# A change to a kernel

A Trainium2 kernel in raw Bass. Each change is traced through the code before it is run; then its result is given, and at the end why.

## The inputs

From the reference program:

~~~python
kernel_name = 'mk_decoder_postln_d2_seqx_r8_5334b3'
~~~

The reference program's inputs, by name, type and shape:

~~~text
x: float32 [16, 128, 256]
ctx_2048: float32 [16, 128, 256]
L0_attn_W: float32 [512, 256]
L0_attn_b: float32 [512]
L0_xattn_ssm_kernel: float32 [16, 256]
L0_xattn_D: float32 [16]
L0_ffn_select_weight: float32 [8, 256, 8]
L0_ffn_select_mean_diff: float32 [8, 256]
L0_ffn_imp_center: float32 [8]
L0_ffn_imp_slope: float32 [8]
L0_ffn_lora_update: float32 [8, 256, 8]
L0_ffn_lora_degen: float32 [8, 256, 8]
L0_ffn_bias_w: float32 [8, 256]
L0_ffn_debias_w: float32 [8, 256]
L1_attn_Wq: float32 [256, 256]
L1_attn_Wk: float32 [64, 256]
L1_attn_Wv: float32 [64, 256]
L1_attn_Wo: float32 [256, 256]
L1_xattn_ln_w: float32 [256]
L1_xattn_ln_b: float32 [256]
L1_xattn_wq: float32 [2048, 256]
L1_xattn_wq_scale: float32 []
L1_xattn_q_in_scale: float32 [256]
L1_xattn_wqx: float32 [2048, 256]
L1_xattn_wqx_scale: float32 []
L1_xattn_qx_in_scale: float32 [256]
L1_xattn_wk: float32 [1024, 256]
L1_xattn_wk_scale: float32 []
L1_xattn_k_in_scale: float32 [256]
L1_xattn_wv: float32 [1024, 256]
L1_xattn_wv_scale: float32 []
L1_xattn_v_in_scale: float32 [256]
L1_xattn_w_kv_x: float32 [2048, 256]
L1_xattn_qln_w: float32 [128]
L1_xattn_qln_b: float32 [128]
L1_xattn_kln_w: float32 [128]
L1_xattn_kln_b: float32 [128]
L1_xattn_qxln_w: float32 [128]
L1_xattn_qxln_b: float32 [128]
L1_xattn_kxln_w: float32 [128]
L1_xattn_kxln_b: float32 [128]
L1_xattn_wproj: float32 [256, 4096]
L1_xattn_proj_w_scale: float32 []
L1_xattn_proj_in_scale: float32 []
L1_xattn_proj_smooth: float32 [4096]
L1_ffn_w_gate: float32 [256, 8]
L1_ffn_w1: float32 [8, 256, 512]
L1_ffn_w3: float32 [8, 256, 512]
L1_ffn_w2: float32 [8, 512, 256]
~~~

## The kernel

This version passes the check below. Parts that the changes do not touch are left out, as marked.

~~~python
import numpy as np
import concourse.bass as bass
from concourse import mybir
from contextlib import ExitStack
F32, F32R, BF16 = mybir.dt.float32, mybir.dt.float32r, mybir.dt.bfloat16
I32, U16 = mybir.dt.int32, mybir.dt.uint16
ACT = mybir.ActivationFunctionType
ALU = mybir.AluOpType
AX = mybir.AxisListType
B, S, C = 16, 128, 256
P = 128
CB = C // P
TOK = B * S
# ... lines 14 to 22 left out
HQ, HKV, HD = 16, 4, 16
G, D = 8, 128
UW = 4 * D
PAIRS = G // 2
# ... lines 27 to 31 left out
E, I = 8, 512
IB = I // P
SOFTCAP = 30.0
PIECE = 2
UP_PIECES = 2 * E // PIECE
ROWS = 32
WARM_UNITS, WARM_PRODUCTS, WARM_AT_END, BY_PE = 4, (3, 4), 15, (0, 2, 3, 7)
# ... lines 39 to 49 left out
class Links:
    def __init__(self, eng, sem):
        self.eng, self.sem, self.base, self.n, self.i, self.per = eng, sem, 0, 0, None, 0
# ... lines 53 to 57 left out
    def __call__(self, ins):
# ... lines 59 to 61 left out
        self.eng.wait_ge(self.sem, at if self.i is None else self.i * self.per + at)
# ... lines 63 to 94 left out
        def sem(name):
            held.append(nc.alloc_semaphore(name=name))
            return held[-1]
# ... lines 98 to 151 left out
class RowNorm:
# ... lines 153 to 156 left out
        self.spread, self.rstd, self.shift, self.fall = (sbuf(ctx, f"{tag}_{n}", [P, B], F32) for n in (
            "spread", "rstd", "shift", "fall"))
# ... lines 159 to 182 left out
    def deviations(self, pool, power, tg):
# ... lines 184 to 187 left out
        pool.tensor_tensor(self.rstd[:, g], self.spread[:, g], power[:, g], ALU.pow).then_inc(self.rstds, 1)
    def fallen_by_act(self, act, tg):
        g = self.group(tg)
        act.wait_ge(self.means, 4 * tg + 4)
        act.activation(self.fall[:, g], self.mean_var[:, g, 0], ACT.Copy, scale=-1.0).then_inc(self.falls, 1)
# ... lines 193 to 196 left out
    def shifted_by_pool(self, pool, tg):
# ... lines 198 to 200 left out
        pool.tensor_tensor(self.shift[:, g], self.fall[:, g], self.rstd[:, g], ALU.mult).then_inc(self.shifts, 1)
# ... lines 202 to 206 left out
    def normed_by_dve(self, dve, tg):
        for b in self.dve_rows(tg):
            dve.tensor_scalar(self.X[:, b, :], self.tile(b), self.mean_var[:, b, 0:1], self.rstd[:, b:b + 1],
                              ALU.subtract, ALU.mult).then_inc(self.by_dve, 1)
    def normed_by_act(self, act, tg):
        act.wait_ge(self.shifts, tg + 1)
        for b in self.act_rows(tg):
            act.activation(self.X[:, b, :], self.tile(b), ACT.Identity, bias=self.shift[:, b:b + 1],
                           scale=self.rstd[:, b:b + 1]).then_inc(self.by_act, 1)
# ... lines 216 to 233 left out
class Centring:
# ... lines 235 to 240 left out
    def load(self, sp, io):
        for w in range(2 * PAIRS):
            cross, p = divmod(w, PAIRS)
            sp.dma_start(self.raw[:, w, :, :], io["wcross" if cross else "wself"][2 * p:2 * p + 2, :, :].rearrange(
                "g (k p) n -> p (g k) n", p=P)).then_inc(self.loaded[w], 16)
    def folds(self, act, col, cols):
        for j, (si, sw) in enumerate((("sq", "wsq"), ("sk", "wsk"), ("sv", "wsv"), ("sqx", "wsqx"))):
            act.activation(self.fold[:, j, :], cols(si), ACT.Copy, scale=col(sw)).then_inc(self.folded, 1)
        act.wait_ge(self.folded, 4)
    def weight(self, act, io, w):
        heads = [(i, h) for i in range(PIECES) for h in range(4 if i < CB else 2)]
        cross, raw, total = w // PAIRS, self.raw, self.total
        act.wait_ge(self.loaded[w], 16)
        for i, h in heads:
# ... lines 255 to 257 left out
            act.activation(x, x, ACT.Copy, scale=scale, accum_out=total[:, w % 2, i, h:h + 1]).then_inc(self.summed, 1)
        for i in range(CB, PIECES):
            if not cross:
                x = raw[:, w, i, 2 * D:UW]
                act.activation(x, x, ACT.Copy, scale=self.fold[:, 2, i % CB:i % CB + 1]).then_inc(self.shifted, 1)
        act.wait_ge(self.summed, len(heads) * (w + 1))
        act.activation(total[:, w % 2, 0:CB, :], total[:, w % 2, 0:CB, :], ACT.Copy, scale=-1.0 / D).then_inc(self.means, 1)
# ... lines 265 to 272 left out
def front_layer(routed, nc, io, sem, sbuf, X, XT, small, ident, ps, col, cols):
    UNITS, RING, AHEAD = 2 * CH, 8, 3
    ctx = ExitStack()
    with ctx:
# ... lines 277 to 295 left out
        s_kv, s_conv, s_prod, s_red, s_add, s_added = (sem("b_" + n) for n in ("kv", "conv", "prod", "red", "add", "added"))
# ... lines 297 to 305 left out
        with nc.Block() as block:
# ... lines 307 to 319 left out
            def _(pe):
# ... lines 321 to 332 left out
                def convolve(n):
                    t, (lo, hi) = tz[:, n % CH, :], conv_banks(n)
                    pe.wait_ge(s_kv, n + 1)
# ... lines 336 to 442 left out
            def _(pool):
# ... lines 444 to 461 left out
                def products(n):
# ... lines 463 to 470 left out
                    ins.then_inc(s_kv, 1)
# ... lines 472 to 616 left out
class RoutedWeights:
# ... lines 618 to 648 left out
    def combine(self, dve):
# ... lines 650 to 654 left out
        dve.tensor_tensor(pairs(pr[:, :, 0:SEL]), pairs(wf[:, :, 0:SEL]),
                          m.unsqueeze(3).to_broadcast([P, CB, NE0, NS0]), ALU.mult).then_inc(self.multiplied, 1)
        dve.tensor_tensor(pairs(pr[:, :, SEL:SEL + UPD]), pairs(wf[:, :, SEL:SEL + UPD]),
                          self.deb[:, :, :].unsqueeze(3).to_broadcast([P, CB, NE0, NS0]), ALU.mult).then_inc(self.multiplied, 1)
# ... lines 659 to 672 left out
def routed_layer(weights, causal, nc, io, sem, sbuf, X, XT, small, ident, ps, col, cols):
    ctx = ExitStack()
    with ctx:
# ... lines 676 to 690 left out
        fall, spread, power, rstd, shift = (sbuf(ctx, "c_" + n, [P, B], F32) for n in ("fall", "spread", "power", "rstd", "shift"))
        s_sq = sem("c_sq")
        d_pad = sem("c_dpad")
        s_mm, s_z, s_ex, s_mk, s_t, s_te, s_o, s_x, s_link = (
            sem("c_" + n) for n in ("mm", "z", "ex", "mk", "t", "te", "o", "x", "link"))
        s_row, s_mean, s_small, s_rstd, s_shift, s_by_act, s_by_dve, s_turned, s_kept, s_last = (
            sem("c_" + n) for n in ("row", "mean", "small", "rstd", "shift", "by_act", "by_dve", "turned", "kept", "last"))
# ... lines 698 to 703 left out
        with nc.Block() as block:
# ... lines 705 to 713 left out
            def _(pool):
                pool.memset(power[:, :], -0.5).then_inc(s_small, 1)
                causal.fill(pool)
                for g in range(GROUPS):
# ... lines 718 to 721 left out
                    pool.tensor_tensor(rstd[:, group(g)], spread[:, group(g)], power[:, group(g)], ALU.pow).then_inc(s_rstd, 1)
                    pool.wait_ge(s_rstd, g + 1)
                    pool.tensor_tensor(shift[:, group(g)], fall[:, group(g)], rstd[:, group(g)], ALU.mult).then_inc(s_shift, 1)
            @block.tensor
            def _(pe):
# ... lines 727 to 754 left out
                for b in range(B):
# ... lines 756 to 760 left out
                    if b % 2:
                        mm.then_inc(s_o, 1)
# ... lines 763 to 773 left out
            def _(act):
# ... lines 775 to 778 left out
                for q in range(B // 4):
                    act.wait_ge(s_t, q + 1)
                    act.activation(mkt[:, 4 * q:4 * q + 4, :],
                                   ps[q][0:UPD + NE0, :].rearrange("p (b s) -> p b s", b=4), ACT.Copy).then_inc(s_te, 1)
                def normed(g):
                    act.wait_ge(s_shift, g + 1)
                    for b in by_act(g):
                        act.activation(X[:, b, :], X[:, b, :], ACT.Identity, bias=shift[:, b:b + 1],
                                       scale=rstd[:, b:b + 1]).then_inc(s_by_act, 1)
# ... lines 788 to 802 left out
            def _(dve):
# ... lines 804 to 843 left out
                def residual(b):
                    dve.wait_ge(s_o, b // 2 + 1)
# ... lines 846 to 861 left out
                for b in by_dve(GROUPS - 1):
                    dve.tensor_scalar(X[:, b, :], X[:, b, :], mean_var[:, b, 0:1], rstd[:, b:b + 1],
                                      ALU.subtract, ALU.mult).then_inc(s_by_dve, 1)
# ... lines 865 to 867 left out
class CausalWeights:
# ... lines 869 to 887 left out
    def pack(self, act):
        act.wait_ge(self.loaded, self.LOADS)
        for k in range(CB):
            for r in range(2):
                wide = self.wide_q[:, k, :].rearrange("p (t r h s) -> p r t h s", t=2, r=2, h=HKV)[:, r, :, :, 0:HD]
                act.activation(self.wq[:, k, :].rearrange("p (t h r d) -> p r t h d", t=2, h=HKV, r=2)[:, r, :, :, :],
                               wide, ACT.Copy).then_inc(self.packed, 1)
        for r in range(2):
            act.activation(self.wk[:, :, :].rearrange("p k (h r d) -> p r k h d", h=HKV, r=2)[:, r, :, :, :],
                           self.wide_k[:, :, :].rearrange("p k (h s) -> p k h s", h=HKV)[:, :, :, 0:HD],
                           ACT.Copy).then_inc(self.packed, 1)
# ... lines 899 to 909 left out
        self.b, self.n, self.par = b, b, b % 2
def causal_layer(held_weights, row_stats, quant, nc, io, sem, sbuf, X, XT, small, ident, ps, col, cols):
    ctx = ExitStack()
    with ctx:
# ... lines 914 to 925 left out
        pt = sbuf(ctx, "pt_", [P, HKV, 2, 2, P], F32)
# ... lines 927 to 932 left out
        first, second = (sbuf(ctx, "d_" + n, [P, B], F32) for n in ("first", "second"))
# ... lines 934 to 942 left out
        KEYS, VALUES = C, C + P
# ... lines 944 to 952 left out
        with nc.Block() as block:
# ... lines 954 to 990 left out
            def _(pe):
# ... lines 992 to 1053 left out
                def out(u):
# ... lines 1055 to 1057 left out
                    mm.then_inc(s_o, 1)
# ... lines 1059 to 1061 left out
            def _(act):
                act.wait_ge(own.zeroed, 3)
                def values(u):
# ... lines 1065 to 1068 left out
                    act.activation(v[:, u.b % 3, :, 0:P].rearrange("p r (h s) -> p r h s", h=HKV)[:, :, :, 0:HD],
                                   bP[:, VALUES:VALUES + HKV * HD].rearrange("p (h d) -> p h d", h=HKV).unsqueeze(1)
                                   .to_broadcast([P, 2, HKV, HD]), ACT.Copy).then_inc(s_v, 1)
# ... lines 1072 to 1086 left out
                def rows_scaled(u):
# ... lines 1088 to 1091 left out
                    act.activation(lnx[:, u.par, :], X[:, u.b, :], ACT.Copy, scale=second[:, u.b:u.b + 1]).then_inc(s_lnx, 1)
                batches([(values, 1), (rows_scaled, 5), (high, 1), (exps, 2)])
            @block.vector
            def _(dve):
# ... lines 1096 to 1106 left out
                def keys(u):
# ... lines 1108 to 1110 left out
                    dve.tensor_tensor(kd[:, u.par, :, :], bP[:, KEYS:KEYS + P].unsqueeze(1).to_broadcast([P, 2, P]),
                                      side1[:, :].unsqueeze(2).to_broadcast([P, 2, P]), ALU.mult).then_inc(s_k, 1)
# ... lines 1113 to 1125 left out
                def turned(h):
                    def stage(u):
# ... lines 1128 to 1131 left out
                        dve.tensor_copy(pt[:, h, :, :, :].rearrange("p t r s -> p (t r s)"), bT[n % 2][:, :]).then_inc(s_cp, 1)
# ... lines 1133 to 1143 left out
                def row_normed(u):
                    dve.wait_ge(s_first, u.b + 1)
                    dve.tensor_scalar(X[:, u.b, :], X[:, u.b, :], mean_var[:, u.b, 0:1], first[:, u.b:u.b + 1],
                                      ALU.subtract, ALU.mult).then_inc(s_normed, 1)
                def context(u):
                    dve.wait_ge(s_c, u.b + 1)
                    if u.b >= 2:
                        dve.wait_ge(s_o, u.b - 1)
                    dve.tensor_copy(cxt[:, u.par, :, :].rearrange("p t s -> p (t s)"), bF[:, 0:C]).then_inc(s_cc, 1)
                def residual(u):
                    dve.wait_ge(s_o, u.b + 1)
# ... lines 1155 to 1158 left out
                batches([(row_moments, 4), (row_normed, 5), (maximum(0), 2), (turned(2), 3), (maximum(1), 2), (turned(3), 3), (maximum(2), 2), (reciprocal(0), 2),
                         (maximum(3), 2), (keys, 0), (queries, 0), (turned_row, 6), (reciprocal(1), 2), (context, 3), (turned(0), 2), (reciprocal(2), 2),
                         (residual, 3), (statistics, 3), (turned(1), 2), (reciprocal(3), 2)])
                dve.wait_ge(s_cp, len(turns))
class Weights:
    def __init__(self, tag, quant, first, io, sem, sbuf, ctx):
        self.quant, self.first, self.io = quant, first, io
        self.st = sbuf(ctx, tag + "st", [P, PIECES, UW], F32)
# ... lines 1167 to 1169 left out
    def count(self, w, i, pieces=PIECES):
        return (w - self.first) * pieces + i + 1
# ... lines 1172 to 1175 left out
    def load(self, sp, w):
        if w > self.first:
            sp.wait_ge(self.s_lo, self.count(w - 1, PIECES - 1))
        sp.dma_start(self.st[:, :, :], self.io["centred"][w, :, :, :]).then_inc(self.d_w, 16)
    def load_rows(self, sp, w):
        if w > self.first:
            sp.wait_ge(self.s_plo, self.count(w - 1, 1, 2))
        cross, p = divmod(w, PAIRS)
        sp.dma_start(self.rows[:, :, :, :].rearrange("p g h n -> p (g h) n"),
                     self.io["wproj"][cross, 4 * p:4 * p + 4, :, :].rearrange("h p n -> p h n")).then_inc(self.d_p, 16)
    def high(self, act, w, i):
        act.wait_ge(self.d_w, 16 * (w - self.first) + 16)
        act.activation(self.quant.whi[:, w % 2, i // CB, i % CB, :], self.raw(w, i), ACT.Copy).then_inc(self.s_hi, 1)
    def low(self, pool, w, i):
        pool.wait_ge(self.s_hi, self.count(w, i))
        pool.tensor_tensor(self.quant.wlo[:, w % 2, i // CB, i % CB, :], self.raw(w, i),
                           self.quant.whi[:, w % 2, i // CB, i % CB, :].bitcast(F32), ALU.subtract).then_inc(self.s_lo, 1)
    def rows_high(self, act, w, i):
        act.wait_ge(self.d_p, 16 * (w - self.first) + 16)
        act.activation(self.quant.phi[:, w % 2, i, :, :], self.raw_rows(w, i), ACT.Copy).then_inc(self.s_phi, 1)
    def rows_low(self, pool, w, i):
        pool.wait_ge(self.s_phi, self.count(w, i, 2))
        pool.tensor_tensor(self.quant.plo[:, w % 2, i, :, :], self.raw_rows(w, i),
                           self.quant.phi[:, w % 2, i, :, :].bitcast(F32), ALU.subtract).then_inc(self.s_plo, 1)
class Quant:
    def __init__(self, ctx, sbuf):
        self.whi = sbuf(ctx, "whi", [P, 2, 2, CB, UW], F32R)
        self.wlo = sbuf(ctx, "wlo", [P, 2, 2, CB, UW], F32R)
# ... lines 1204 to 1209 left out
    def constants(self, dve, col, cols):
# ... lines 1211 to 1214 left out
        for h, names in enumerate((("qw", "qb", "kw", "kb"), ("qxw", "qxb", "kxw", "kxb"))):
            for j, name in enumerate(names):
                k = (float(D) ** -0.5 if j < 2 else 1.0) * (1.0 if j % 2 else float(D) ** 0.5)
                ins = dve.tensor_scalar(self.aff[:, h, j:j + 1], col(name), k, None, ALU.mult)
        return ins
def quant_layer(columns_ctx, rows_ctx, row_stats, quant, rows_stored, w2_stored, nc, io, sem, sbuf, **args):
    args = dict(nc=nc, io=io, sem=sem, sbuf=sbuf, **args)
    ctx = ExitStack()
    with ctx:
        xq = sbuf(ctx, "xq", [P, 3, CB, TOK], F32R)
        with ExitStack() as inner:
            round_codes(inner, xq, quant, **args)
        columns_ctx.close()
        xcross = sbuf(rows_ctx, "xcross", [P, CB, TOK], F32R, side="right")
        attention(xq, xcross, row_stats, quant, rows_stored, w2_stored, **args)
def round_codes(ctx, xq, quant, nc, io, sem, sbuf, X, XT, small, ident, ps, col, cols):
# ... lines 1231 to 1234 left out
    halves = [slice(h * HALF, (h + 1) * HALF) for h in range(2)]
# ... lines 1236 to 1242 left out
    def code(n, q):
        return xq[:, n // CB, n % CB, q * W512:(q + 1) * W512]
    def bank(n, q):
        return ps[(n * TILES + q) % 8][:, :]
    with nc.Block() as block:
# ... lines 1248 to 1256 left out
        def _(pe):
            for _ in range(3):
                pe.matmul(ps[7][:, 0:2 * P], ident[:, :], ident[:, :].unsqueeze(1).to_broadcast([P, 2, P]), start=True, stop=True)
            pe.wait_ge(s_signs, 4)
            for n in range(N):
                for q in range(TILES):
# ... lines 1263 to 1267 left out
                    at = slice(q * W512, (q + 1) * W512)
# ... lines 1269 to 1272 left out
        def _(act):
            def scaled(n):
                if n >= 3:
                    act.wait_ge(s_z, (n - 2) * TILES)
                for h in (halves if n == 0 else [slice(0, TOK)]):
                    act.activation(y[:, n % 3, h], XT[:, n % CB, h], ACT.Copy,
# ... lines 1279 to 1281 left out
            for n in range(N):
                if n + 2 < N:
                    scaled(n + 2)
                for q in range(BY_ACT):
                    act.wait_ge(s_z, n * TILES + q + 1)
                    act.activation(code(n, q), bank(n, q), ACT.Copy).then_inc(s_acted, 1)
# ... lines 1288 to 1326 left out
class Pair:
    def __init__(self, n):
        self.n, self.w, self.b = n, n // B, n % B
        self.cross, self.p = divmod(self.w, PAIRS)
        self.slot, self.par, self.place = self.w % 2, n % 2, n % 4
# ... lines 1332 to 1338 left out
def attention(xq, xcross, row_stats, quant, rows_stored, w2_stored, nc, io, sem, sbuf, X, XT, small, ident, ps, col, cols):
    ctx = ExitStack()
    QW = 2 * D
    HEADS = 4
    UNITS = 2 * PAIRS * B
    SELF = PAIRS * B
    KEYS, VALUES, CROSS = 1, 2, 3
# ... lines 1346 to 1348 left out
    with ctx:
        weights = Weights("aw_", quant, 1, io, sem, sbuf, ctx)
        raw = sbuf(ctx, "raw_context", [P, 4, CB, S], F32)
        w2_low = sbuf(ctx, "w2_rest", [P, 2 * I], F32R)
        w2_high = sbuf(ctx, "w2_top", [P, 2 * I], F32R)
        d_w2, s_w2_high, s_w2_low = (sem("u_w2_" + n) for n in ("loaded", "high", "low"))
        stat = sbuf(ctx, "stat", [P, 2, 18], F32)
        var = sbuf(ctx, "var", [P, 2, 6], F32)
        half = sbuf(ctx, "half", [P, 6], F32)
        deps = sbuf(ctx, "deps", [P, 6], F32)
        rstd = sbuf(ctx, "rstd", [P, 2, 8], F32)
        spare = sbuf(ctx, "spare", [P, 8 * UW], F32)
        qn = spare[:, 0:2 * UW].rearrange("p (i h d) -> p i h d", i=2, h=HEADS)
# ... lines 1362 to 1367 stand in the diff
        rec = sbuf(ctx, "rec_", [P, 2, HEADS], F32)
        y = sbuf(ctx, "y", [P, 2, HEADS * S], BF16)
        m = sbuf(ctx, "m", [P, 2, HEADS * S], BF16)
        t = sbuf(ctx, "t", [P, 2, HEADS * S], BF16)
        z = sbuf(ctx, "z", [P, 2, HEADS * S], F32R)
        mean_var = sbuf(ctx, "row_mean_var", [P, B, 2], F32)
        spread = sbuf(ctx, "row_spread", [P, B], F32)
        scale, fall, shift = (sbuf(ctx, "row_" + n, [P, B], F32) for n in ("scale", "fall", "shift"))
        s_fall, s_shift, s_last_normed = sem("u_fall"), sem("u_shift"), sem("u_last_normed")
# ... lines 1377 to 1380 left out
        names = ("cst", "chi", "clo", "q", "kv", "stat", "var", "rstd", "qn", "kvn", "tq", "tk", "qt", "kt", "sc", "neg",
                 "ex", "rec", "pn", "tp", "pt", "o", "y", "yc", "p2", "m", "t", "z", "w", "x")
        (s_cst, s_chi, s_clo, s_q, s_kv, s_stat, s_var, s_rstd, s_qn, s_kvn, s_tq, s_tk, s_qt, s_kt, s_sc, s_neg,
         s_ex, s_rec, s_pn, s_tp, s_pt, s_o, s_y, s_yc, s_p2, s_m, s_t, s_z, s_w, s_x) = (sem(f"u_{n}") for n in names)
        bQ, bKV, bTQ, bTK, bS, bR, bO, bW = ps
        def columns(j, b):
            return (xcross[:, :, :] if j == CROSS else xq[:, j, :, :])[:, :, b * S:(b + 1) * S]
# ... lines 1388 to 1396 left out
        def late_place(i):
            q, k = divmod(i, CB)
            return k, slice(q * W512, (q + 1) * W512)
        def context(u, after):
            b = u.n - (SELF - B) - after
            return b if 0 <= b < B else None
        def w2_half(u):
            return slice(0, I) if u.b == 3 else slice(I, 2 * I) if u.b == 13 else None
        def piece(u, first, every, count):
            i, off = divmod(u.b - first, every)
            return i if u.w + 1 < 2 * PAIRS and off == 0 and 0 <= i < count else None
        with nc.Block() as block:
            @block.sync
            def _(sp):
                def load_weights(u):
                    if piece(u, 1, 1, 1) is not None:
# ... lines 1413 to 1427 left out
                def load_context(u):
                    b = context(u, -2)
                    if b is None:
# ... lines 1431 to 1435 left out
                    sp.dma_start(raw[:, b % 4, :, :], io["ctxT"].rearrange("(k p) n -> p k n", p=P)[
                        :, :, b * S:(b + 1) * S]).then_inc(d_c[b % 4], 16)
                def store_rows(u):
# ... lines 1439 to 1441 left out
                    for name in ("rows_x", "sums"):
                        sp.dma_start(io[name][u.b * S:(u.b + 1) * S, :], X[:, u.b, :]).then_inc(rows_stored, 16)
                in_steps([(load_w2, 0), (load_weights, 0), (load_context, 0), (store_w2, 0), (store_rows, 7)])
            @block.tensor
            def _(pe):
                pe.wait_ge(s_cst, 3)
                def queries(u):
# ... lines 1449 to 1452 left out
                    if u.n == SELF:
                        pe.wait_ge(s_late_z, LATE)
                    x = columns(CROSS if u.cross else 0, u.b)
# ... lines 1456 to 1459 left out
                def keys_values(u):
                    if u.n >= 1:
                        pe.wait_ge(s_kvn, u.n)
                    if u.w and u.b == 0:
                        pe.wait_ge(weights.s_lo, weights.count(u.w, PIECES - 1))
                    if u.cross:
# ... lines 1466 to 1468 left out
                        for k in range(CB):
                            pe.matmul(bKV[:, :], hi[:, k, :], whi[:, u.slot, 1, k, :], start=(k == 0), stop=False)
                            pe.matmul(bKV[:, :], hi[:, k, :], wlo[:, u.slot, 1, k, :], start=False, stop=False)
                            mm = pe.matmul(bKV[:, :], lo[:, k, :], whi[:, u.slot, 1, k, :], start=False, stop=(k == CB - 1))
                    else:
                        for a, e, j in ((0, QW, KEYS), (QW, UW, VALUES)):
                            x = columns(j, u.b)
                            for k in range(CB):
                                pe.matmul(bKV[:, a:e], x[:, k, :], whi[:, u.slot, 1, k, a:e], start=(k == 0), stop=False)
                                mm = pe.matmul(bKV[:, a:e], x[:, k, :], wlo[:, u.slot, 1, k, a:e], start=False,
                                               stop=(k == CB - 1))
                    mm.then_inc(s_kv, 1)
                def turn_q(u):
# ... lines 1482 to 1484 left out
                    for h in range(HEADS):
                        mm = pe.transpose(bTQ[:, h * S:(h + 1) * S], qn[:, u.par, h, :], ident[:, :])
                    mm.then_inc(s_tq, 1)
                def turn_k(u):
                    pe.wait_ge(s_kvn, u.n + 1)
                    if u.n >= 1:
                        pe.wait_ge(s_kt, u.n)
                    for h in range(2):
                        mm = pe.transpose(bTK[:, h * S:(h + 1) * S], kvn[:, u.place, h, :], ident[:, :])
                    mm.then_inc(s_tk, 1)
                def scores(u):
                    pe.wait_ge(s_qt, u.n + 1)
                    pe.wait_ge(s_kt, u.n + 1)
                    if u.n >= 1:
                        pe.wait_ge(s_ex, u.n)
                    for h in range(HEADS):
                        mm = pe.matmul(bS[:, h * S:(h + 1) * S], qkt[:, u.par, h, :], qkt[:, u.par, HEADS + h // 2, :],
                                       start=True, stop=True)
                    mm.then_inc(s_sc, 1)
                def turn_p(u):
# ... lines 1505 to 1510 stand in the diff
                def values(u):
# ... lines 1512 to 1517 stand in the diff
                    mm.then_inc(s_o, 1)
                def products_of_rows(u):
                    pe.wait_ge(s_z, u.n + 1)
                    if u.n >= 1:
                        pe.wait_ge(s_x, u.n)
                    if u.w and u.b == 0:
                        pe.wait_ge(weights.s_plo, weights.count(u.w, 1, 2))
                    for h in range(HEADS):
                        for part in (phi, plo):
                            mm = pe.matmul(bW[:, 0:C], z[:, u.par, h * S:(h + 1) * S], part[:, u.slot, h // 2, h % 2, :],
                                           start=(h == 0 and part is phi), stop=(h == HEADS - 1 and part is plo))
# ... lines 1529 to 1549 left out
            def _(act):
                def late_scaled(u):
                    i = late(u, 0)
                    if i is None:
# ... lines 1554 to 1557 left out
                    act.activation(late_y[i % 2], XT[:, k, at], ACT.Copy, scale=quant.inv[:, CROSS, k:k + 1]
                                   ).then_inc(s_late_y, 1)
                def context_high(u):
                    b = context(u, 3)
                    if b is None:
                        return
                    act.wait_ge(d_c[b % 4], 16 * (b // 4) + 16)
                    act.wait_ge(s_kv, SELF - B + b + 1)
                    act.activation(columns(CHI, b), raw[:, b % 4, :, :], ACT.Copy).then_inc(s_chi, 1)
                def prepare(u):
                    i = piece(u, 5, 2, PIECES)
                    if i is not None:
                        if u.w:
                            act.wait_ge(s_kv, u.w * B)
                        weights.high(act, u.w + 1, i)
                    i = piece(u, 10, 2, 2)
                    if i is not None:
# ... lines 1575 to 1578 left out
                    if part is not None:
                        act.wait_ge(d_w2, 16 * u.w + 16)
                        act.activation(w2_high[:, part], w2_low[:, part].bitcast(F32), ACT.Copy).then_inc(s_w2_high, 1)
                def turned_q(u):
# ... lines 1583 to 1585 left out
                    a = aff[:, u.cross, :]
                    act.activation(qkt[:, u.par, 0:HEADS, :], bTQ[:, :].rearrange("p (h s) -> p h s", h=HEADS),
                                   ACT.Identity, bias=a[:, 1:2], scale=a[:, 0:1]).then_inc(s_qt, 1)
                def turned_k(u):
# ... lines 1590 to 1592 left out
                    a = aff[:, u.cross, :]
                    act.activation(qkt[:, u.par, HEADS:HEADS + 2, :], bTK[:, 0:2 * S].rearrange("p (h s) -> p h s", h=2),
                                   ACT.Identity, bias=a[:, 3:4], scale=a[:, 2:3]).then_inc(s_kt, 1)
                def exps(u):
                    act.wait_ge(s_neg, u.n + 1)
                    if u.n >= 2:
                        act.wait_ge(s_tp, u.n - 1)
                    for h in range(HEADS):
                        ins = act.activation(pr[:, u.par, h, :], bS[:, h * S:(h + 1) * S], ACT.Exp,
                                             bias=neg[:, u.par, h:h + 1], accum_out=tot[:, u.par, h:h + 1])
                    ins.then_inc(s_ex, 1)
                def turned_p(u):
# ... lines 1605 to 1611 stand in the diff
                        act.wait_ge(s_t, u.n - 1)
                    for h in range(HEADS):
                        head = HEADS * u.w + h
                        ins = act.activation(y[:, u.par, h * S:(h + 1) * S], bO[:, h * S:(h + 1) * S], ACT.Copy,
                                             scale=invsm[:, head:head + 1])
                    ins.then_inc(s_y, 1)
                def row_normed(u):
                    if u.last and u.b < B - 1:
                        act.wait_ge(s_shift, u.b + 1)
# ... lines 1621 to 1627 stand in the diff
                pool.memset(half[:, :], -0.5).then_inc(s_cst, 1)
                pool.memset(rstd[:, :, :], 1.0).then_inc(s_cst, 1)
                pool.memset(deps[:, :], D * LN_EPS).then_inc(s_cst, 1)
                pool.wait_ge(s_cst, 3)
                def late_rounded(u):
                    i = late_end(u)
                    if i is None:
                        return
                    k, at = late_place(i)
                    pool.wait_ge(s_late_t, i + 1)
                    pool.tensor_tensor(xcross[:, k, at], late_y[i % 2], late_m[i % 2], ALU.subtract).then_inc(s_late_z, 1)
                def context_low(u):
                    b = context(u, 4)
                    if b is None:
                        return
                    pool.wait_ge(s_chi, b + 1)
                    pool.tensor_tensor(columns(CLO, b), raw[:, b % 4, :, :], columns(CHI, b).bitcast(F32),
                                       ALU.subtract).then_inc(s_clo, 1)
                def prepare(u):
                    i = piece(u, 5, 2, PIECES)
                    if i is not None:
                        if u.w:
                            pool.wait_ge(s_kv, u.w * B)
                        weights.low(pool, u.w + 1, i)
                    i = piece(u, 10, 2, 2)
                    if i is not None:
# ... lines 1654 to 1657 left out
                    if part is not None:
                        pool.wait_ge(s_w2_high, 2 * u.w + 1 + (part.start > 0))
                        pool.tensor_tensor(w2_low[:, part], w2_low[:, part].bitcast(F32), w2_high[:, part].bitcast(F32),
                                           ALU.subtract).then_inc(s_w2_low, 1)
                def deviation(u):
                    pool.wait_ge(s_stat, u.n + 1)
# ... lines 1664 to 1666 left out
                    if u.n >= 2:
                        pool.wait_ge(s_qn, u.n - 1)
                        pool.wait_ge(s_kvn, u.n - 1)
                    pool.tensor_tensor(rstd[:, u.par, 0:6], v, half[:, :], ALU.pow).then_inc(s_rstd, 1)
                def normalise(u):
                    pool.wait_ge(s_rec, u.n + 1)
                    pool.tensor_tensor(pr[:, u.par, :, :], pr[:, u.par, :, :],
                                       rec[:, u.par, :].unsqueeze(2).to_broadcast([P, HEADS, S]), ALU.mult).then_inc(s_pn, 1)
                def rounded(u):
# ... lines 1676 to 1678 left out
                    pool.tensor_tensor(z[:, u.par, :], t[:, u.par, :], m[:, u.par, :], ALU.subtract).then_inc(s_z, 1)
                def row_deviation(u):
                    if not u.last:
                        return
                    b = slice(u.b, u.b + 1)
# ... lines 1684 to 1695 left out
            def _(dve):
                dve.wait_ge(s_cst, 3)
                def late_clamp(u):
                    i = late(u, 0)
                    if i is not None:
# ... lines 1701 to 1703 left out
                def late_power(u):
                    i = late(u, 1)
                    if i is not None:
# ... lines 1707 to 1709 left out
                def late_magic(u):
                    i = late(u, 2)
                    if i is not None:
# ... lines 1713 to 1715 left out
                def late_rounding(u):
                    i = late(u, 3)
                    if i is not None:
                        dve.wait_ge(s_late_m, i + 1)
                        dve.tensor_tensor(late_y[i % 2], late_y[i % 2], late_m[i % 2], ALU.add).then_inc(s_late_t, 1)
                def query_statistics(u):
# ... lines 1722 to 1724 left out
                    for h in range(2):
                        two = bQ[:, h * QW:(h + 1) * QW].rearrange("p (h d) -> p d h", h=2)
                        dve.bn_stats(stat[:, u.par, 6 * h:6 * h + 6], two)
                def key_statistics(u):
                    dve.wait_ge(s_kv, u.n + 1)
                    two = bKV[:, 0:QW].rearrange("p (h d) -> p d h", h=2)
                    dve.bn_stats(stat[:, u.par, 12:18], two).then_inc(s_stat, 1)
                def apply_q(u):
                    dve.wait_ge(s_rstd, u.n + 1)
                    if u.n >= 2:
                        dve.wait_ge(s_tq, u.n - 1)
                    dve.tensor_tensor(qn[:, u.par, :, :], bQ[:, :].rearrange("p (h d) -> p h d", h=HEADS),
                                      rstd[:, u.par, 0:4].unsqueeze(2).to_broadcast([P, HEADS, D]), ALU.mult).then_inc(s_qn, 1)
                def apply_kv(u):
# ... lines 1739 to 1746 stand in the diff
                        dve.wait_ge(s_ex, u.n - 1)
                    dve.tensor_reduce(neg[:, u.par, :], bS[:, :].rearrange("p (h s) -> p h s", h=HEADS),
                                      AX.X, ALU.max, negate=True).then_inc(s_neg, 1)
                def reciprocals(u):
                    dve.wait_ge(s_ex, u.n + 1)
                    if u.n >= 2:
                        dve.wait_ge(s_pn, u.n - 1)
                    dve.reciprocal(rec[:, u.par, :], tot[:, u.par, :]).then_inc(s_rec, 1)
# ... lines 1755 to 1769 left out
                def residual(u):
                    dve.wait_ge(s_w, u.n + 1)
                    dve.scalar_tensor_tensor(X[:, u.b, :], bW[:, 0:C], pscale[:, 0:1], X[:, u.b, :], ALU.mult, ALU.add
                                             ).then_inc(s_x, 1)
                    if u.last:
                        dve.wait_ge(s_x, u.n + 1)
                        dve.bn_stats(row_stats[:, u.b, :], X[:, u.b, :]).then_inc(s_row, 1)
                def row_moments(u):
                    if u.last:
                        dve.wait_ge(s_row, u.b + 1)
# ... lines 1780 to 1786 stand in the diff
                                  ).then_inc(s_last_normed, 1)
                dve.wait_ge(s_last_normed, 1)
class Experts:
    def __init__(self, ctx, sbuf, nc, stored, w2_stored):
        self.gate = sbuf(ctx, "moe_gate", [P, CB, ROWS], F32)
        self.low = sbuf(ctx, "w_low", [P, 2, E, 2 * I], F32R)
        self.high = sbuf(ctx, "w_high", [P, 2, E, 2 * I], F32R)
        self.w2 = sbuf(ctx, "w2", [P, E, 2 * I], F32R)
# ... lines 1795 to 1799 left out
    def place(self, q):
        e, i = divmod(q, 2)
        return i, slice(e * PIECE, (e + 1) * PIECE)
    def load_up(self, sp, io, pieces):
        for q in pieces:
            i, e = self.place(q)
            sp.dma_start(self.low[:, i, e, :].bitcast(F32).rearrange("p e (k n) -> p e k n", k=CB),
                         io[("w1", "w3")[i]][e].rearrange("e (k p) n -> p e k n", p=P)).then_inc(self.up_loaded[q], 16)
    def load_w2(self, sp, io):
        sp.wait_ge(self.w2_stored, 16 * 2 * E)
        for half in range(2):
            e = slice(half * E // 2, (half + 1) * E // 2)
            sp.dma_start(self.w2[:, e, :].bitcast(F32), io["w2_high"][e].rearrange("e p n -> p e n")).then_inc(self.w2_loaded, 16)
    def split_high(self, act, q):
        i, e = self.place(q)
        act.wait_ge(self.up_loaded[q], 16)
        act.activation(self.high[:, i, e, :], self.low[:, i, e, :].bitcast(F32), ACT.Copy).then_inc(self.s_hi, 1)
    def split_low(self, dve, q):
        i, e = self.place(q)
        dve.wait_ge(self.s_hi, q + 1)
        dve.tensor_tensor(self.low[:, i, e, :], self.low[:, i, e, :].bitcast(F32),
                          self.high[:, i, e, :].bitcast(F32), ALU.subtract).then_inc(self.s_lo, 1)
def gate_layer(experts, nc, io, sem, sbuf, X, small, ident, ps, col, cols):
    ctx = ExitStack()
    with ctx:
# ... lines 1825 to 1831 left out
        with nc.Block() as block:
            @block.sync
            def _(sp):
                sp.dma_start(gate[:, :, 0:E], io["w_gate"].rearrange("(k p) n -> p k n", p=P)).then_inc(d_gate, 16)
                experts.load_up(sp, io, range(0, UP_PIECES // 2))
                for name in ("rows_x", "sums"):
                    sp.dma_start(io[name][(B - 1) * S:B * S, :], X[:, B - 1, :]).then_inc(experts.stored, 16)
# ... lines 1839 to 1862 left out
            def _(act):
                for tg in range(NTG):
                    act.wait_ge(s_turned, tg * 2 + 1)
                    act.activation(XT[:, 0, tg * W512:(tg + 1) * W512], ps[tg * 2][:, :], ACT.Copy).then_inc(s_left, 1)
# ... lines 1867 to 1877 left out
def moe_layer(experts, nc, io, sem, sbuf, X, small, ident, ps, col, cols):
# ... lines 1879 to 1884 left out
    with ctx:
# ... lines 1886 to 1922 left out
        fall, spread_, power, rstd, shift = (sbuf(ctx, "f_" + n, [P, B], F32) for n in ("fall", "spread", "power", "rstd", "shift"))
        s_stats, s_mean, s_fall, s_rstd, s_shift, s_by_act, s_by_dve = (sem("f_" + n) for n in (
            "stats", "mean", "fall", "rstd", "shift", "by_act", "by_dve"))
# ... lines 1926 to 1935 left out
        lg, ex, p_, one, two, mask, pos, count, all_ones, tri, ones, past, lane = buf[:13]
# ... lines 1937 to 1944 left out
        quarter = lambda q: slice(4 * q, 4 * q + 4)
# ... lines 1946 to 1952 left out
        both = spare[:, 3 * B * E:5 * B * E].rearrange("p (j b e) -> p j b e", j=2, e=E)
        spread = lambda a, c, n: a[:, c // 2, c % 2 * CHUNK:c % 2 * CHUNK + CHUNK].unsqueeze(2).to_broadcast([P, CHUNK, n])
        PER = 3
        PEEL = NT // PER
        TURN_X, UP, DOWN, ADD = 2, 3, 4, 5
        def slot(u):
            return u.b_par * PER + u.g
        def chunks(q):
            i, e = experts.place(q)
            first = BY_PE.index(q) * PIECE * CB
            return [(first + n * CB + k, (i, e.start + n, slice(k * I, (k + 1) * I))) for n in range(PIECE) for k in range(CB)]
        with nc.Block() as block:
# ... lines 1965 to 1992 left out
            def _(pe):
                def subtract(q):
# ... lines 1995 to 2002 left out
                subtract(0)
# ... lines 2004 to 2058 left out
                def down(u):
                    place = (u.g + DOWN) % PER
                    if u.peeled and u.n == NT - 1 and place == 0:
                        place = PER
# ... lines 2063 to 2083 left out
            def _(act):
                act.activation(minus[:, :], ident[:, :], ACT.Copy, scale=-1.0).then_inc(s_minus, 1)
# ... lines 2086 to 2090 left out
                def keep(q):
                    for at, (i, e, c) in chunks(q):
                        act.wait_ge(s_diff, at + 1)
                        act.activation(low[:, i, e, c], turns[at % len(turns)][:, :], ACT.Copy).then_inc(s_left, 1)
# ... lines 2095 to 2103 left out
                def turned_x(u):
# ... lines 2105 to 2107 left out
                    act.activation(xhi[:, slot(u) % 2, :], bX[:, 0:C], ACT.Copy).then_inc(s_xh, 1)
# ... lines 2109 to 2113 left out
                def turned_h(u):
# ... lines 2115 to 2117 left out
                    act.activation(ht_hi[:, slot(u) % 2, :], bH[:, :], ACT.Copy).then_inc(s_he, 1)
                skewed(act, NT // PER, PER, [(turned_h, DOWN), (turned_x, TURN_X), (silu, UP)], PEEL)
                for q in range(QUARTERS // 2):
                    act.wait_ge(s_mean, q + 1)
                    act.activation(fall[:, quarter(q)], mean_var[:, quarter(q), 0], ACT.Copy, scale=-1.0).then_inc(s_fall, 1)
                for q in range(QUARTERS // 2):
                    act.wait_ge(s_shift, q + 1)
                    for b in by_act(q):
                        act.activation(X[:, b, :], X[:, b, :], ACT.Identity, bias=shift[:, b:b + 1],
                                       scale=rstd[:, b:b + 1]).then_inc(s_by_act, 1)
                act.wait_ge(s_by_act, sum(len(by_act(q)) for q in range(QUARTERS)))
            @block.gpsimd
            def _(pool):
# ... lines 2131 to 2167 left out
                for q in range(QUARTERS):
# ... lines 2169 to 2171 left out
                    pool.tensor_tensor(rstd[:, quarter(q)], spread_[:, quarter(q)], power[:, quarter(q)], ALU.pow).then_inc(s_rstd, 1)
# ... lines 2173 to 2178 left out
            def _(dve):
# ... lines 2180 to 2188 left out
                dve.tensor_tensor(p_[:, :, :], lg[:, :, :], over(mx[:, :]), ALU.subtract).then_inc(s_d, 1)
# ... lines 2190 to 2204 left out
                dve.tensor_tensor(mask[:, :, :], one[:, :, :], two[:, :, :], ALU.add).then_inc(s_mask, 1)
# ... lines 2206 to 2286 left out
                def scaled(q):
                    dve.wait_ge(s_rstd, q + 1)
                    for b in by_dve(q):
                        dve.tensor_scalar(X[:, b, :], X[:, b, :], mean_var[:, b, 0:1], rstd[:, b:b + 1],
                                          ALU.subtract, ALU.mult).then_inc(s_by_dve, 1)
# ... lines 2292 to 2353 left out
~~~

## The check

Each version is built for the chip and then run in the instruction-level simulator with its race detector on. The run must end, and the outputs must be finite and agree with the reference within bounds. A version can fail by a data race, a semaphore race, a deadlock, NaN or inf, wrong values, a read of memory that it has not written, or a refusal by the build. The simulator fills memory that was never written with NaN and refuses most reads of bytes that still belong to an earlier tile.

## Change 1, to the kernel above

~~~diff
--- before.py
+++ after.py
@@ -1362,6 +1362,10 @@
         kvn = spare[:, 2 * UW:6 * UW].rearrange("p (i h d) -> p i h d", i=4, h=HEADS)
         pt = spare[:, 6 * UW:8 * UW].rearrange("p (i n) -> p i n", i=2)
         qkt = sbuf(ctx, "qkt", [P, 2, HEADS + 2, S], F32)
+        parts = xq[:, VALUES, :, :].rearrange("p k n -> p (k n)")
+        v_hi, v_lo = (parts[:, i * 2 * UW:(i + 1) * 2 * UW].rearrange("p (i h d) -> p i h d", i=4, h=2) for i in range(2))
+        p_hi, p_lo = (parts[:, (4 + 2 * i) * UW:(6 + 2 * i) * UW].rearrange("p (i n) -> p i n", i=2) for i in range(2))
+        s_v_high, s_p_low = sem("u_v_high"), sem("u_p_low")
         neg = sbuf(ctx, "neg_", [P, 2, HEADS], F32)
         pr = sbuf(ctx, "pr_", [P, 2, HEADS, S], F32)
         tot = sbuf(ctx, "tot", [P, 2, HEADS], F32)
@@ -1505,6 +1509,8 @@
                     pe.wait_ge(s_pn, u.n + 1)
                     if u.n >= 1:
                         pe.wait_ge(s_pt, u.n)
+                    if u.n > SELF:
+                        pe.wait_ge(s_p_low, u.n - SELF)
                     for h in range(HEADS):
                         mm = pe.transpose(bR[:, h * S:(h + 1) * S], pr[:, u.par, h, :], ident[:, :])
                     mm.then_inc(s_tp, 1)
@@ -1512,6 +1518,16 @@
                     pe.wait_ge(s_pt, u.n + 1)
                     if u.n >= 1:
                         pe.wait_ge(s_y, u.n)
+                    if u.cross:
+                        for v, p, first in ((v_hi, p_hi, True), (v_lo, p_hi, False), (v_hi, p_lo, False)):
+                            if p is p_lo:
+                                pe.wait_ge(s_p_low, u.n - SELF + 1)
+                            for w in range(2):
+                                two = slice(w * 2 * S, (w + 1) * 2 * S)
+                                mm = pe.matmul(bO[:, two], v[:, u.place, w, :], p[:, u.par, two], start=(first and w == 0),
+                                               stop=(p is p_lo and w == 1), skip_group_check=True)
+                        mm.then_inc(s_o, 1)
+                        return
                     for w in range(2):
                         two = slice(w * 2 * S, (w + 1) * 2 * S)
                         mm = pe.matmul(bO[:, two], kvn[:, u.place, 2 + w, :], pt[:, u.par, two], start=True, stop=True)
@@ -1605,7 +1621,15 @@
                     act.wait_ge(s_tp, u.n + 1)
                     if u.n >= 2:
                         act.wait_ge(s_o, u.n - 1)
-                    act.activation(pt[:, u.par, :], bR[:, :], ACT.Copy).then_inc(s_pt, 1)
+                    act.activation((p_hi if u.cross else pt)[:, u.par, :], bR[:, :], ACT.Copy).then_inc(s_pt, 1)
+                def value_high(u):
+                    if not u.cross:
+                        return
+                    act.wait_ge(s_kv, u.n + 1)
+                    if u.n >= SELF + 4:
+                        act.wait_ge(s_o, u.n - 3)
+                    act.activation(v_hi[:, u.place, :, :], bKV[:, QW:UW].rearrange("p (h d) -> p h d", h=2), ACT.Copy
+                                   ).then_inc(s_v_high, 1)
                 def scaled(u):
                     act.wait_ge(s_o, u.n + 1)
                     if u.n >= 2:
@@ -1621,7 +1645,7 @@
                         act.activation(X[:, u.b, :], X[:, u.b, :], ACT.Identity, bias=shift[:, u.b:u.b + 1],
                                        scale=scale[:, u.b:u.b + 1]).then_inc(s_normed, 1)
                 in_steps([(turned_q, 2), (turned_k, 2), (prepare, 0), (context_high, 0), (scaled, 4), (row_normed, 8), (late_scaled, 0), (exps, 2),
-                          (turned_p, 3)])
+                          (turned_p, 3), (value_high, 0)])
                 act.wait_ge(s_normed, B - 1)
             @block.gpsimd
             def _(pool):
@@ -1739,8 +1763,22 @@
                     dve.wait_ge(s_rstd, u.n + 1)
                     if u.n >= 4:
                         dve.wait_ge(s_o, u.n - 3)
+                    if u.cross:
+                        dve.tensor_tensor(kvn[:, u.place, 0:2, :], bKV[:, 0:QW].rearrange("p (h d) -> p h d", h=2),
+                                          rstd[:, u.par, 4:6].unsqueeze(2).to_broadcast([P, 2, D]), ALU.mult)
+                        dve.wait_ge(s_v_high, u.n - SELF + 1)
+                        dve.tensor_tensor(v_lo[:, u.place, :, :], bKV[:, QW:UW].rearrange("p (h d) -> p h d", h=2),
+                                          v_hi[:, u.place, :, :].bitcast(F32), ALU.subtract).then_inc(s_kvn, 1)
+                        return
                     dve.tensor_tensor(kvn[:, u.place, :, :], bKV[:, :].rearrange("p (h d) -> p h d", h=HEADS),
                                       rstd[:, u.par, 4:8].unsqueeze(2).to_broadcast([P, HEADS, D]), ALU.mult).then_inc(s_kvn, 1)
+                def low_p(u):
+                    if not u.cross:
+                        return
+                    dve.wait_ge(s_pt, u.n + 1)
+                    if u.n >= 2:
+                        dve.wait_ge(s_o, u.n - 1)
+                    dve.tensor_tensor(p_lo[:, u.par, :], bR[:, :], p_hi[:, u.par, :].bitcast(F32), ALU.subtract).then_inc(s_p_low, 1)
                 def maxima(u):
                     dve.wait_ge(s_sc, u.n + 1)
                     if u.n >= 2:
@@ -1780,7 +1818,7 @@
                         dve.bn_aggr(mean_var[:, u.b, :], row_stats[:, u.b, :]).then_inc(s_mean, 1)
                 in_steps([(row_moments, 6), (apply_kv, 1), (maxima, 2), (query_statistics, 0), (clamp, 4), (key_statistics, 0), (power, 4),
                           (magic, 4), (reciprocals, 2), (rounding, 4), (late_rounding, 0), (late_magic, 0), (late_power, 0),
-                          (late_clamp, 0), (residual, 5), (apply_q, 0)])
+                          (late_clamp, 0), (low_p, 3), (residual, 5), (apply_q, 0)])
                 last = slice(B - 1, B)
                 dve.wait_ge(s_scale, B)
                 dve.tensor_scalar(X[:, B - 1, :], X[:, B - 1, :], mean_var[:, B - 1, 0:1], scale[:, last], ALU.subtract, ALU.mult
~~~

### Trace

1. Hunks in order.
- Definitions: `parts` flattens `xq[:, VALUES]`. `v_hi`, `v_lo`, `p_hi`, `p_lo` are cut from it, and the semaphores `s_v_high`, `s_p_low` are new.
- `turn_p` (PE): an added wait on `s_p_low` before rewriting bank bR.
- `values` (PE): for cross units, six F32R products into bO instead of two fp32 ones.
- `turned_p` (ACT): the destination becomes `p_hi` for cross units. New `value_high` (ACT) reads bKV columns QW:UW into `v_hi`.
- ACT `in_steps`: `(value_high, 0)` comes last.
- `apply_kv` (DVE): the cross form is two instructions, with a wait on `s_v_high` between them. New `low_p` (DVE) reads bR and `p_hi` and writes `p_lo`.
- DVE `in_steps`: `(low_p, 3)` comes before `residual`.

2. Shapes. `xq` is [P, 3, CB, TOK] with CB = 2 and TOK = 2048, so `parts` has 4096 columns; UW = 512.
- `v_hi` is 0:1024 and `v_lo` is 1024:2048, each 4 x 2 x 128.
- `p_hi` is (4)*512:(6)*512 = 2048:3072 and `p_lo` is 3072:4096, each 2 x 512.

The four are disjoint and fill the slot exactly. No SBUF is added.

3. Is the VALUES slot dead when first rewritten? Its printed reader is `x = columns(j, u.b)` in the self branch of `keys_values`. SELF = 64. The first write is `value_high` at n = 64 after `act.wait_ge(s_kv, u.n + 1)`, that is 65, which follows the products of unit 63 on PE. That reader is finished. The context pieces also live in `xq`, at CHI and CLO, and those constants are in lines left out. If either equals VALUES, the context would be overwritten. This stays open and is not counted.

4. Values of the operands. The old value columns of `kvn` were multiplied by `rstd[:, u.par, 6:8]`. `pool.memset(rstd[:, :, :], 1.0)` sets those, and only `rstd[:, u.par, 0:6]` is rewritten, so the factor was 1. Dropping it is harmless. ACT and DVE write F32R tiles, so the products receive operands stored as F32R. The sum hi*hi + lo*hi + hi*lo leaves out only lo*lo, which is tiny.

5. Accumulation in bO. The first product, w = 0 with `v_hi`, `p_hi`, has `start` true and clears the bits of the whole bank. The w = 1 product has `start` false, finds its columns clear and overwrites. The next four find the bits set and add. This is the idiom the Trainium skill gives on its PSUM page: first_mm only on the first matmul issued there, over disjoint columns. The earlier contents of bO are protected by `pe.wait_ge(s_y, u.n)`.

6. Who delivers the operands to PE? At n = 64, `values` waits for s_pt 65 (`p_hi`), and for s_p_low 1 before the third pair. `v_hi` and `v_lo` come through s_kvn: `turn_k` waits for `s_kvn, u.n + 1`, and its transposes feed the scores and probabilities of that same unit. The s_kvn increment is on the second DVE instruction, which itself waited for `s_v_high`. Operand delivery is ordered.

7. Reuse of the slots. At n = 68 `value_high` rewrites place 0 after s_o 65, so values(64) is done. `apply_kv` likewise waits for `s_o, u.n - 3`. For p, at n = 66 both `turned_p` and `low_p` wait for s_o 65. values(64) waited for `s_p_low`, so `low_p`'s read of `p_hi` is covered as well.

8. Bank bR has two readers now. `low_p` waits for `s_pt, u.n + 1`, so the ACT read is complete first. At n = 65 `turn_p` waits for s_p_low 1, after `low_p`(64). The last wait, at n = 127, is 63 and is reachable. No overlap on bR.

9. Bank bKV also has a new second reader. Is it treated with the same care? On ACT:
- `act.wait_ge(s_kv, u.n + 1)`, then for n >= 68 only `act.wait_ge(s_o, u.n - 3)`, then the read of `bKV[:, QW:UW]`.

On DVE, `key_statistics`, same unit, lag 0:
- `dve.wait_ge(s_kv, u.n + 1)`, then `dve.bn_stats(stat[:, u.par, 12:18], two)` over `bKV[:, 0:QW]`.

At n = 64 both are released by the same increment, s_kv = 65. `value_high` has no wait on s_stat or any DVE event of unit 64. `key_statistics`(64) has no wait on s_v_high; the only such wait is in `apply_kv`(64), one DVE step later. Nothing orders the two.

10. Could the position on the queues order them? ACT ends step 64 with `value_high`(64) after `exps`(62), which needed s_neg 63 from `maxima`(62), placed before `key_statistics`(64) in DVE step 64. DVE then passes `query_statistics`(64) and `clamp`(60) and reaches `key_statistics`(64). Neither chain covers completion of the other's bKV read. The middle and last units, 96 and 127, repeat this.

11. Do disjoint columns save it? bKV is one of the eight entries of `ps`, a single 2 KiB bank of 512 fp32 columns, and both reads span all 128 partitions. The Trainium skill's PSUM page says two different engines on one bank and quadrant at once raise PSUM_COLLISION, ScalarE read against VectorE read included, and disjoint columns of the bank do not help. With nothing ordering the two, only a different bank or quadrant is safe.

12. A second instance sits in `apply_kv`. Its first cross instruction reads `bKV[:, 0:QW]` before `dve.wait_ge(s_v_high, u.n - SELF + 1)`. It waits for s_rstd and s_o, and s_rstd follows from s_stat and the Pool power, not from ACT. If ACT is late, this read also meets `value_high`. The second instruction is ordered. The write by `keys_values`(n+1) is ordered too, since its s_kvn wait covers both readers.

13. Deadlock. `value_high`(n) waits for kv(n), which needs `apply_kv`(n-1), which needs `value_high`(n-1): a forward chain. `low_p`(u) in DVE step u+3 needs `turned_p`(u) in ACT step u+3, which precedes `value_high`(u+3). The remaining risk is that PE meets `values`(u) ahead of kv(u+3), because `key_statistics`(u+3) stands before `low_p`(u) on DVE. The PE order is left out, so no cycle can be shown.

14. Weighing. Slots, accumulation bits and operand handshakes hold. The fault met first should be at unit 64: ACT's new read of bKV and DVE's `bn_stats` of the same bank, both freed by s_kv = 65 with nothing between them. The open points are whether the check counts read against read, the hidden CHI and CLO, and the hidden PE order. The forecast is an unordered PSUM bank conflict on bKV.

Verdict before the run: it fails with a data race (chance of passing: 36 in 100).

### Result

The version failed with a data race.

~~~text
PsumBankConflict: PSUM bank conflict (core 0): Activation READ(ps1) and the earlier DVE READ(ps1) both use PSUM bank 1, partitions 0-31, and nothing orders them: the earlier instruction is DVE instruction #1501 and engine Activation is only synchronized with DVE instructions through #1497.
Prior Instruction I-18881 : DVE BNStats wait:S[u_kv]>=65 out=[dt.float32@stat_set+12:[[36, 128], [1, 6]]] in=[dt.float32@ps1_set:[[512, 128], [1, 128], [128, 2]]]  update:S[u_stat]++1
Current Instruction I-13614 : ACT Activation wait:S[u_kv]>=65 out=[dt.float32r@xq_set+8192:[[12288, 128], [1, 256]]] in=[dt.float32@ps1_set+256:[[512, 128], [1, 256]], 0, 1, 0] func=ActivationFunctionType.Copy  update:S[u_v_high]++1
~~~

## Trying a fix

Step 9 found it: `DVE BNStats` and the Activation read of `ps1` both wait only for `u_kv` 65, unit 64. Step 12 found the sibling read in `apply_kv`. Repair needs `s_stat` before `value_high`, and `s_v_high` before the first cross instruction of `apply_kv`.

~~~diff
--- before.py
+++ after.py
@@ -1627,4 +1627,5 @@
                         return
                     act.wait_ge(s_kv, u.n + 1)
+                    act.wait_ge(s_stat, u.n + 1)
                     if u.n >= SELF + 4:
                         act.wait_ge(s_o, u.n - 3)
@@ -1765,7 +1766,7 @@
                         dve.wait_ge(s_o, u.n - 3)
                     if u.cross:
+                        dve.wait_ge(s_v_high, u.n - SELF + 1)
                         dve.tensor_tensor(kvn[:, u.place, 0:2, :], bKV[:, 0:QW].rearrange("p (h d) -> p h d", h=2),
                                           rstd[:, u.par, 4:6].unsqueeze(2).to_broadcast([P, 2, D]), ALU.mult)
-                        dve.wait_ge(s_v_high, u.n - SELF + 1)
                         dve.tensor_tensor(v_lo[:, u.place, :, :], bKV[:, QW:UW].rearrange("p (h d) -> p h d", h=2),
                                           v_hi[:, u.place, :, :].bitcast(F32), ALU.subtract).then_inc(s_kvn, 1)
~~~

The reads of bKV now form a chain: `bn_stats`, `value_high`, both `apply_kv` instructions, then `keys_values` of the next unit. The new `s_stat` wait needs only DVE work ahead of `key_statistics`, whose printed ACT inputs stand before `value_high` in the same step, so a new cycle is unlikely. The left-out CHI and CLO slots and the PE order, which may clash with `low_p`, could still hide a second fault; a pass is likelier. Chance of passing: 79 in 100.

The patched version passed the check.

The pass confirms that the two moved or added waits together end the conflict on bKV; neither hunk was tested alone, and the patched version was not run on a chip. The patch cures the fault and keeps the whole change. It gives up the overlap of `value_high` with `key_statistics` and with the first `apply_kv` read. The kept `s_kv` wait is redundant, since `s_stat` implies it.

## Why change 1 failed

The Trainium skill's PSUM page decides it: two engines on one bank and quadrant need an order, reads included. Before the change the printed readers of bKV were all on DVE, one in-order queue, and `keys_values` waited on s_kvn before the next write.

A chip would be exposed too: the page measured ScalarE-read against VectorE-read raising PSUM_COLLISION, with colliding readers mostly getting wrong data. This kernel on a chip: not run.

The trace in hindsight. Steps 9 to 11 decided it, and they hold. The message settles that the check counts two reads.

Step 12 named a second overlap that the message does not report. The patched version removes it as well, by moving the s_v_high wait above the first cross read.

Step 3 left CHI and CLO open and step 13 left the PE order open, both on left-out lines. The patched version keeps the VALUES slot and the `low_p` handshakes and passes, so neither doubt fails the check.

To carry over. When a change gives a second engine an access to a PSUM bank that another engine already uses, check that each pair of their accesses in the same quadrant, reads included, is ordered by a wait or a chain of waits; disjoint columns and a shared producer semaphore do not order them.
